# A change to a kernel

A Trainium2 kernel in raw Bass. Each change is traced through the code before it is run; then its result is given, and at the end why.

## The inputs

From the reference program:

~~~python
kernel_name = 'mk_perceiver_d1_seqx_r4_9be328'
~~~

The reference program's inputs, by name, type and shape:

~~~text
x: float32 [16, 64, 256]
ctx_1024: float32 [16, 1601, 256]
L0_xattn_Wq: float32 [256, 256]
L0_xattn_bq: float32 [256]
L0_xattn_Wk: float32 [256, 256]
L0_xattn_bk: float32 [256]
L0_xattn_Wv: float32 [256, 256]
L0_xattn_bv: float32 [256]
L0_xattn_Wo: float32 [256, 256]
L0_xattn_bo: float32 [256]
L0_attn_Wqkv: float32 [256, 768]
L0_attn_bqkv: float32 [768]
L0_attn_Wout: float32 [256, 256]
L0_attn_bout: float32 [256]
L0_ffn_wg: float32 [256, 8]
L0_ffn_W: float32 [8, 256, 256]
L0_ffn_b: float32 [8, 256]
~~~

## The kernel

This version passes the check below. Parts that the changes do not touch are left out, as marked.

~~~python
import numpy as np
import concourse.bass as bass
from concourse import mybir
from contextlib import ExitStack
P = 128
D = 256
KT = D // P
HEADS = 16
DH = D // HEADS
B = 16
SQ = 64
SK = 1601
NCH = -(-SK // P)
SKP = SK + SK % 2
LAST = SK - (NCH - 1) * P
HP = HEADS // 2
TILES = B * SQ // P
E = 8
CAP = B * SQ // E
EPS = 1e-5
VW = 66
OW = 65
NPAR = 4
NSB = 2
QSENT = 16 * 3 * 4
LANES = 4
C_ID, C_TRI, C_MASK, C_J, C_DESC, C_ROPE = 0, 128, 256, 264, 266, 274
NCONST = C_ROPE + 2 * DH
NPIECE = -(-SK // 512)
KUNITS = KT * NPIECE
VUNITS = -(-NCH // 2)
NKV = KUNITS + VUNITS
MUNITS = HP * NPIECE
NM = MUNITS + 2
KV_SLOTS = [[0, 1], [2, 3], [8, 9], [4], [5], [6], [7, 10], [11], [12], [13], [], [], [14]]
M_COUNT = [0, 0, 0, 2, 3, 3, 3, 3, 3, 4, 4, 4, 3]
M_SLOTS = [list(range(sum(M_COUNT[:k]), sum(M_COUNT[:k + 1]))) for k in range(NCH)]
PE_ORDER = "0mKm1mwWKm"
PE_FIRST = "KmR0mK1mwWKm"
DVE_ORDER = "mmpaKmKm"
DVE_FIRST = "KmmpaKmKm"
ACT_ORDER = "0K1K"
ACT_FIRST = "KR0K1K"
LOW_AT = [0, 0, 0, 0]
SHIFT_SLOT = 10
SHIFT_POS = [M_SLOTS[SHIFT_SLOT][0], NM - 1]
def q_at(hp):
    return 2 * (hp % 4) + hp // 4
def front_pos(m):
    return m + (m >= SHIFT_POS[0])
KV_POS = {u: n for n, u in enumerate(u for slot in KV_SLOTS for u in slot)}
GPS_CHUNKS = list(range(4, NCH))
DVE_CHUNKS = [k for k in range(NCH) if k not in GPS_CHUNKS]
def piece(n):
    return n * 512, min(512, SK - n * 512)
def keys_of(k):
    return k * P, (P if k < NCH - 1 else LAST)
ONES2 = float(np.array([0x3F803F80], np.uint32).view(np.float32)[0])
class Step:
    def __init__(self, i, u):
        self.i, self.u, self.par = i, u, u % 2
        self.front = i is not None or u < B
        self.attend = i is not None or 1 <= u <= B
        self.tail = i is not None or u >= 2
    def at(self, n, c):
        return n * self.u + c if self.i is None else self.i * (2 * n) + (n * self.u + c)
    def half(self, c):
        return self.u // 2 + c if self.i is None else self.i + (self.u // 2 + c)
def wait(eng, sem, step, n, c):
    if step.i is None and n * step.u + c <= 0:
        return
    assert n * step.u + c > 0
    eng.wait_ge(sem, step.at(n, c))
def run_steps(eng, emit, upto, last):
    emit(Step(None, 0))
    emit(Step(None, 1))
    with eng.Fori(0, (upto - 2) // 2) as i:
        emit(Step(i, 2))
        emit(Step(i, 3))
    for u in range(upto, last):
        emit(Step(None, u))
def last_use(k, slots_now, slots_before):
    for j in range(k - 1, -1, -1):
        if slots_now[j] == slots_now[k]:
            return j
    n = len(slots_before)
    for j in range(n - 1, -1, -1):
        if slots_before[j] == slots_now[k]:
            return j - n
    raise ValueError(k)
S_BANK = [h % NSB for h in range(2 * NCH)]
P_SLOT = [[(k + par) % NPAR for k in range(NCH)] for par in range(2)]
S_PREV = [last_use(h, S_BANK, S_BANK) for h in range(2 * NCH)]
P_PREV = [[last_use(k, P_SLOT[par], P_SLOT[1 - par]) for k in range(NCH)] for par in range(2)]
def build(nc, x, ctxT, wqT, wkT, wvT, bqk, woT, wqkv, wout, brows, wg, weT, be, consts, ones2, out):
    f32, bf16 = mybir.dt.float32, mybir.dt.bfloat16
    ALU, ACT, AX = mybir.AluOpType, mybir.ActivationFunctionType, mybir.AxisListType
    ctx = ExitStack()
    with ctx:
        def sb(name, shape, dt=f32):
            return ctx.enter_context(nc.sbuf_tensor(name, shape, dt))
        def sem(name):
            return ctx.enter_context(nc.semaphore(name))
        cst = sb("cst", [P, NCONST])
        ident, tri = cst[:, C_ID:C_ID + P], cst[:, C_TRI:C_TRI + P]
        mask8, jmask = cst[:, C_MASK:C_MASK + 8], cst[:, C_J:C_J + 2]
        desc, rope = cst[:, C_DESC:C_DESC + E], cst[:, C_ROPE:C_ROPE + 2 * DH]
        ident_bf = sb("ident_bf", [P, P], bf16)
        ones_f = sb("ones_f", [P, P])
        half_neg = sb("half_neg", [P, TILES])
        x_all = sb("x_all", [P, TILES * D])
        att_all = sb("att_all", [P, TILES * D])
# ... lines 113 to 138 left out
        qhi = [plow[0], plow[1]]
        qlo = [plow[2], plow[3]]
        qbd_hi = kstack[1][:, 0:4, :].rearrange("p a n -> p (a n)")[:, 0:B * 2 * P]\
            .rearrange("p (b t c) -> p b t c", b=B, t=KT)
        qbd_lo = kstack[1][:, 4:8, :].rearrange("p a n -> p (a n)")[:, 0:B * 2 * P]\
            .rearrange("p (b t c) -> p b t c", b=B, t=KT)
        q_dram = nc.dram_tensor("q_stacked", [B, 96, HP, P], bf16, kind="Internal").ap()
# ... lines 146 to 153 left out
        be_sb = sb("be_sb", [E, D])
        brow = sb("brow", [P, 6, D])
        we_sb = [cbuf[k][:, :, :].rearrange("p k n -> p (k n)")[:, 0:E * D] for k in range(KT)]
# ... lines 157 to 161 left out
        def carve(n):
            r = min(r for r in range(len(rooms)) if used[r] + n <= rooms[r].shape[1])
            used[r] += n
            return rooms[r][:, used[r] - n:used[r]]
        lanes = range(LANES)
# ... lines 167 to 172 left out
        vbd = [carve(2 * D).rearrange("p (b h j d) -> p b h j d", b=2, h=HP, j=2) for _ in lanes]
        rows_in = [carve(D) for _ in lanes]
        rows_T = [carve(D).rearrange("p (k n) -> p k n", k=KT) for _ in lanes]
        x_a = [carve(D) for _ in lanes]
        x_b = [carve(D) for _ in lanes]
        def lane_tiles(name, shape):
            return [sb(f"{name}_{n}", shape) for n in lanes]
        smax, ssum, srec = (lane_tiles(n, [P, HEADS]) for n in ("smax", "ssum", "srec"))
        stats, mv, ve, rs = lane_tiles("stats", [P, 6]), lane_tiles("mv", [P, 2]), lane_tiles("ve", [P, 1]), \
            lane_tiles("rs", [P, 1])
        lg, ex, eq, mask, keep, wgt = (lane_tiles(n, [P, E]) for n in ("lg", "ex", "eq", "mask", "keep", "wgt"))
        before = lane_tiles("before", [P, E])
        lmax, lneg, lsum, first, gate, spare = (lane_tiles(n, [P, 1]) for n in
                                                ("lmax", "lneg", "lsum", "first", "gate", "spare"))
        wT = lane_tiles("wT", [E, P])
        ps_kv = ctx.enter_context(nc.psum_tensor("ps_kv", [P, 2, 512], f32))
        ps_front = ctx.enter_context(nc.psum_tensor("ps_front", [P, 2, 512], f32))
        ps_score = ctx.enter_context(nc.psum_tensor("ps_score", [P, NSB, 512], f32))
        ps_out = ctx.enter_context(nc.psum_tensor("ps_out", [P, 2, 512], f32))
        bank = [[pair[:, n, :] for n in range(2)] for pair in (ps_kv, ps_front, ps_score, ps_out)]
        ld_ones = sem("ld_ones")
        ld_x, ld_c, ld_w, ld_wq, ld_b, ld_t, ld_e = (
            sem(n) for n in ("ld_x", "ld_c", "ld_w", "ld_wq", "ld_b", "ld_t", "ld_e"))
        ones_set, chain0, ve0_rdy, rs0_rdy = (sem(n) for n in ("ones_set", "chain0", "ve0_rdy", "rs0_rdy"))
        fills_set = sem("fills_set")
        h0_rdy, h0T_ps, h0T_rdy, q_ps, q_rdy, qbd_rdy, q_sent, w_rdy = (
            sem(n) for n in ("h0_rdy", "h0T_ps", "h0T_rdy", "q_ps", "q_rdy", "qbd_rdy", "q_sent", "w_rdy"))
# ... lines 200 to 210 left out
        ev = {n: sem("t_" + n) for n in (
            "att_b", "attT_ps", "attT", "o_ps", "xb", "x1", "stats1", "agg1", "var1", "rs1", "x_b",
            "h1", "h1T_ps", "h1T", "qk_ps", "qk", "v_ps", "v", "rotA", "rotB", "rot",
            "rT_ps", "rT", "kbd", "s_ps0", "s_ps1", "smax0", "smax1", "sub0", "sub1", "exp",
            "ssum", "srec", "pT_ps0", "pT_ps1", "pT", "pv_ps", "att2", "att2T_ps", "att2T",
            "w_ps", "x2", "stats2", "agg2", "var2", "rs2", "h2", "h2T_ps", "h2T",
            "lg_ps", "lg", "lmax", "lneg", "ranked", "first", "mask", "ex", "gate", "loc_ps",
            "keep", "before", "wgt", "wT_ps", "wT", "b_ps", "y0", "y", "out")}
        e_ps = [sem(f"t_e_ps{n}") for n in range(E // 2)]
        y_step = [sem(f"t_y_step{n}") for n in lanes]
        def added(group, n):
            return group * E + n
        def values(eng, group):
            return [eng.snap(group * LANES + (n + 1)) for n in lanes]
        block = ctx.enter_context(nc.Block())
        def kv_bank(step, u):
            return ps_kv[:, (KV_POS[u] + NKV * step.par) % 2, :]
        def c_high(par, k, n0, n):
            return cbuf[par][:, k, :].bitcast(bf16)[:, 2 * n0 + 1:2 * (n0 + n):2]
        def p_high(slot, c0, n):
            return prob[slot][:, :].bitcast(bf16)[:, 2 * c0 + 1:2 * (c0 + n):2]
        @block.sync
        def _(sp):
            sp.dma_start(x_all[:, :].rearrange("p (t d) -> p t d", t=TILES),
                         x.rearrange("(t p) d -> p t d", p=P)).then_inc(ld_x, 16)
            sp.dma_start(wq_sb, wqT.rearrange("(k p) n -> p k n", p=P)).then_inc(ld_wq, 16)
            sp.dma_start(cbuf[0][:, :, :], ctxT[0].rearrange("(k p) n -> p k n", p=P)).then_inc(c_loaded[0], 16)
            def steps(step):
                par = step.par
                now, nxt = step.at(1, 0), step.at(1, 2)
                wait(sp, score_done, step, 2 * NCH, -2 * NCH)
                src = q_dram[bass.ds(now, 1)] if step.i is not None else q_dram[step.u:step.u + 1]
                sp.dma_start(qstack[par][0:96, :, :], src[0]).then_inc(q_loaded, 16)
                for t in range(KT):
                    wait(sp, kv_free, step, NKV, KV_POS[NPIECE * (t + 1) - 1] + 1)
                    for r in range(4):
                        for g, src in enumerate((khigh, klow, khigh)):
                            sp.dma_start(kstack[par][32 * g:32 * g + 32, 4 * t + r, 0:SK],
                                         src[32 * r:32 * r + 32, t, 0:SK]).then_inc(k_stacked[4 * t + r], 16)
                if step.i is not None or step.u + 2 < B:
                    wait(sp, kv_done, step, NKV, NKV)
                    src = ctxT[nxt] if step.i is None else ctxT[bass.ds(nxt, 1)][0]
                    sp.dma_start(cbuf[par][:, :, :], src.rearrange("(k p) n -> p k n", p=P))\
                        .then_inc(c_loaded[par], 16)
            sp.dma_start(kstack[0][96:98, :, :].rearrange("p a n -> p (a n)").bitcast(f32), ones2).then_inc(ld_ones, 16)
            sp.wait_ge(q_ps, 4)
            sp.dma_start(cbuf[1][:, :, :], ctxT[1].rearrange("(k p) n -> p k n", p=P)).then_inc(c_loaded[1], 16)
            sp.wait_ge(qbd_rdy, 4)
            for g, parts in enumerate((qbd_hi, qbd_hi, qbd_lo)):
                for r in range(4):
                    sp.dma_start(q_dram[:, 32 * g:32 * g + 32, 2 * r:2 * r + 2, :].rearrange("b q t c -> q b (t c)"),
                                 parts[32 * r:32 * r + 32, :, :, :].rearrange("q b t c -> q b (t c)")).then_inc(q_sent, 16)
            sp.wait_ge(q_sent, QSENT)
            sp.dma_start(kstack[1][96:98, :, :].rearrange("p a n -> p (a n)").bitcast(f32), ones2).then_inc(ld_ones, 16)
            run_steps(sp, steps, B - 2, B)
            sp.wait_ge(kv_done, NKV * B)
            for k in range(KT):
                sp.dma_start(we_sb[k].rearrange("p (e n) -> p e n", e=E),
                             weT.rearrange("e (k p) n -> k p e n", p=P)[k]).then_inc(ev["out"] if k else ld_e, 16)
            with sp.Fori(0, TILES // LANES) as group:
                due = values(sp, group)
                for n in lanes:
                    row = sp.snap(group * (LANES * P) + n * P)
                    sp.wait_ge(ev["y"], due[n])
                    sp.wait_ge(ld_x, 16)
                    sp.dma_start(out[bass.ds(row, P), :], x_b[n]).then_inc(ev["out"], 16)
            sp.wait_ge(ev["out"], 16 * TILES + 16)
        @block.gpsimd
        def _(pool):
            nc.gpsimd.memset(ones_f[:, :], 1.0).then_inc(ones_set, 1)
            nc.gpsimd.memset(half_neg[:, :], -0.5).then_inc(ones_set, 1)
            pool.dma_start(cst[:, :], consts).then_inc(ld_c, 16)
            pool.dma_start(w_f[0][:, :, :], wkT.rearrange("(k p) n -> p k n", p=P)).then_inc(ld_w, 16)
            pool.dma_start(w_f[1][:, :, :], wvT.rearrange("(k p) n -> p k n", p=P)).then_inc(ld_w, 16)
            pool.dma_start(bcol[:, :, :], bqk).then_inc(ld_b, 16)
            pool.wait_ge(ones_set, 2)
            pool.wait_ge(ve0_rdy, 1)
            nc.gpsimd.tensor_tensor(rs0[:, :], ve0[:, :], half_neg[:, :], ALU.pow).then_inc(rs0_rdy, 1)
            pool.dma_start(wo_sb[:, :, :], woT.rearrange("(k p) n -> p k n", p=P)).then_inc(ld_t, 16)
            pool.dma_start(wqkv_sb[:, :, :], wqkv.rearrange("(k p) n -> p k n", p=P)).then_inc(ld_t, 16)
            pool.dma_start(wout_sb[:, :, :], wout.rearrange("(k p) n -> p k n", p=P)).then_inc(ld_t, 16)
            pool.dma_start(wg_sb[:, :, :], wg.rearrange("(k p) n -> p k n", p=P)).then_inc(ld_t, 16)
            pool.dma_start(be_sb[:, :], be).then_inc(ld_t, 16)
            pool.dma_start(brow[:, :, :].rearrange("p a n -> p (a n)"), brows.partition_broadcast(P)).then_inc(ld_t, 16)
            def low_context(par, quarter):
                for k in (quarter // 2,):
                    for a, n in (((0, 801), (801, 800))[quarter % 2],):
                        nc.gpsimd.tensor_tensor(clow[par][:, k, a:a + n], cbuf[par][:, k, a:a + n],
                                                c_high(par, k, a, n), ALU.subtract).then_inc(clow_done, 1)
            pool.wait_ge(c_loaded[0], 16)
            for quarter in range(4):
                low_context(0, quarter)
            def steps(step):
                par = step.par
                if step.i is not None or step.u + 1 < B:
                    pool.wait_ge(c_loaded[1 - par], ctx_value(step))
                    wait(pool, kv_done, step, NKV, 0)
                    for quarter in range(4):
                        if LOW_AT[quarter] == 0 or not step.attend:
                            low_context(1 - par, quarter)
                if step.attend:
                    b = 1 - par
                    for nth, k in enumerate(GPS_CHUNKS):
                        if step.i is not None or step.u + 1 < B:
                            for quarter in range(4):
                                if nth and LOW_AT[quarter] == nth:
                                    low_context(1 - par, quarter)
                        _, n = keys_of(k)
                        slot = P_SLOT[b][k]
                        wait(pool, exp_done, step, 2 * NCH, 2 * k + 2 - 2 * NCH)
                        wait(pool, pv_done, step, NCH, P_PREV[b][k] + 1 - NCH)
                        nc.gpsimd.tensor_tensor(plow[slot][0:n, :], prob[slot][0:n, :], p_high(slot, 0, HP * P)[0:n],
                                                ALU.subtract).then_inc(plow_gps, 1)
            def ctx_value(step):
                if step.i is None:
                    return 16 * ((step.u + 1) // 2 + 1)
                return step.i * 16 + 16 * ((step.u + 1) // 2 + 1)
            run_steps(pool, steps, B - 2, B + 2)
            with pool.Fori(0, TILES // LANES) as group:
                due = values(pool, group)
                for a in ("1", "2"):
                    for n in lanes:
                        pool.wait_ge(ev["var" + a], due[n])
                        nc.gpsimd.tensor_tensor(rs[n][:, :], ve[n][:, :], half_neg[:, 0:1], ALU.pow)\
                            .then_inc(ev["rs" + a], 1)
        @block.tensor
        def _(pe):
            pe.wait_ge(ld_c, 16)
# ... lines 339 to 378 left out
            def max_scores(step, m):
                par = step.par
                hp, n = divmod(m, NPIECE)
                n0, nn = piece(n)
                bank_free(step, front_pos(m))
                if n == 0:
                    wait(pe, k_stacked[hp], step, 48, 48)
                if m == 0:
                    wait(pe, q_loaded, step, 16, 16)
                nc.tensor.matmul(ps_front[:, front_pos(m) % 2, 0:nn], qstack[par][0:96, q_at(hp), :], kstack[par][0:96, hp, n0:n0 + nn],
                                 start=True, stop=True).then_inc(m_done, 1)
            def bank_free(step, pos, back=0):
                pos, back = (pos - 2, back) if pos >= 2 else (pos - 2 + NM, back + 1)
                if pos in SHIFT_POS:
                    wait(pe, shift_copied, step, 2, SHIFT_POS.index(pos) + 1 - 2 * back)
                else:
                    wait(pe, m_free, step, MUNITS, pos - (pos > SHIFT_POS[0]) + 1 - MUNITS * back)
            def shift_rows(step, half, back):
                wait(pe, shift_ready, step, 2, half + 1 - 2 * back)
                bank_free(step, SHIFT_POS[half], back)
                for j in range(4):
                    mm = nc.tensor.matmul(ps_front[96:98, SHIFT_POS[half] % 2, j * P:(j + 1) * P],
                                          mparts[:, 4 * half + j, :], ident_bf[:, :], start=True, stop=True,
                                          tile_position=(0, 96))
                mm.then_inc(shift_done, 1)
# ... lines 404 to 438 left out
                def weigh_part(k, half):
                    if k >= 2 and step.attend:
                        weigh(step, k - 2, 1, half)
                    if k < 2 and step.tail:
                        weigh(step, NCH - 2 + k, 2, half)
# ... lines 444 to 465 left out
            run_steps(pe, steps, B, B + 2)
            def transposes(dst, src, need, done, value):
                pe.wait_ge(ev[need], value)
                for j in range(src.shape[1] // P):
                    mm = nc.tensor.transpose(dst[:, j * P:(j + 1) * P], src[:, j * P:(j + 1) * P], ident)
                mm.then_inc(ev[done], 1)
            def product(dst, lhsT, rhs, done):
                for k in range(KT):
                    mm = nc.tensor.matmul(dst, lhsT[:, k, :], rhs(k), start=(k == 0), stop=(k == KT - 1))
                mm.then_inc(done, 1)
            pe.wait_ge(ld_t, 16 * 6)
            pe.wait_ge(ld_e, 16)
            pe.wait_ge(ev["out"], 16)
            pe.wait_ge(ones_set, 2)
            with pe.Fori(0, TILES // LANES) as group:
                due = values(pe, group)
                for n in lanes:
                    transposes(bank[n][0], rows_in[n], "att_b", "attT_ps", due[n])
                for n in lanes:
                    pe.wait_ge(ev["attT"], due[n])
# ... lines 486 to 522 left out
                    pe.wait_ge(ev["h2T"], due[n])
                    product(bank[n][0][:, 0:E], rows_T[n], lambda k: wg_sb[:, k, :], ev["lg_ps"])
                for n in lanes:
                    pe.wait_ge(ev["mask"], due[n])
                    pe.wait_ge(ev["before"], due[n])
                    nc.tensor.matmul(bank[n][1][:, 0:E], tri, mask[n][:, :], start=True, stop=False)
                    nc.tensor.matmul(bank[n][1][:, 0:E], ones_f[:, :], before[n][:, :], start=False, stop=True)\
                        .then_inc(ev["loc_ps"], 1)
                for n in lanes:
                    pe.wait_ge(ev["wgt"], due[n])
                    nc.tensor.transpose(bank[n][0][0:E, 0:P], wgt[n][:, :], ident).then_inc(ev["wT_ps"], 1)
                for n in lanes:
                    pe.wait_ge(ev["wT"], due[n])
                    nc.tensor.matmul(bank[n][1][:, 0:D], wT[n][:, :], be_sb[:, :], start=True, stop=True)\
                        .then_inc(ev["b_ps"], 1)
                for e2 in range(E // 2):
                    for n in lanes:
                        if e2 == 1:
                            pe.wait_ge(ev["y0"], due[n])
                        elif e2 > 1:
                            pe.wait_ge(y_step[n], added(group, 2 * (e2 - 1)))
                        product(bank[n][e2 % 2], rows_T[n], lambda k: we_sb[k][:, 2 * e2 * D:2 * (e2 + 1) * D], e_ps[e2])
        @block.scalar
        def _(act):
            for t in range(TILES):
                act.wait_ge(h0T_ps, t + 1)
                for k, hT in enumerate((h0T, h0T2)):
                    cp = nc.scalar.copy(hT[:, t * P:(t + 1) * P], ps_front[:, t % 2, k * P:(k + 1) * P])
                cp.then_inc(h0T_rdy, 1)
            def high_part(step, u):
                par = step.par
                wait(act, kv_done, step, NKV, KV_POS[u] + 1)
                if u < KUNITS:
                    t, n = divmod(u, NPIECE)
                    n0, nn = piece(n)
                    if n == 0:
                        for r in range(4):
                            wait(act, k_stacked[4 * t + r], step, 48, 0)
                    nc.scalar.activation(khigh[:, t, n0:n0 + nn], kv_bank(step, u)[:, 0:nn], ACT.Identity,
                                         bias=bcol[:, 1, t:t + 1]).then_inc(high_done, 1)
                else:
                    c0 = 2 * (u - KUNITS)
                    nch = min(2, NCH - c0)
                    rows = P if c0 + nch < NCH else LAST
                    if u == KUNITS:
                        wait(act, pv_done, step, NCH, -NCH)
                    nc.scalar.copy(vstack[par][0:rows, c0:c0 + nch, :, 0:32],
                                   kv_bank(step, u)[0:rows, 0:nch * D].rearrange("p (c h d) -> p c h d", c=nch, h=HP))\
                        .then_inc(high_done, 1)
            def exponentials(step, h):
                k, e = divmod(h, 2)
                b = 1 - step.par
                _, nn = keys_of(k)
                slot = P_SLOT[b][k]
                wait(act, score_done, step, 2 * NCH, h + 1 - 2 * NCH)
                if e == 0:
                    wait(act, pv_done, step, NCH, P_PREV[b][k] + 1 - NCH)
                nc.scalar.activation(prob[slot][0:nn, e * 512:e * 512 + 512], ps_score[0:nn, S_BANK[h], :], ACT.Exp)\
                    .then_inc(exp_done, 1)
            def copy_shift(step, half, back):
                wait(act, shift_done, step, 2, half + 1 - 2 * back)
                nc.scalar.copy(qstack[(step.par + back) % 2][96:98, half::2, :],
                               ps_front[96:98, SHIFT_POS[half] % 2, :].rearrange("p (h c) -> p h c", h=4))\
                    .then_inc(shift_copied, 1)
# ... lines 587 to 602 left out
            def evacuate(dst, src, need, done, value):
                act.wait_ge(ev[need], value)
                nc.scalar.copy(dst, src).then_inc(ev[done], 1)
            def transposed(src_bank, name, due):
                for n in lanes:
                    evacuate(flat3(rows_T[n]), bank[n][src_bank][:, 0:D], name + "T_ps", name + "T", due[n])
            with act.Fori(0, TILES // LANES) as group:
# ... lines 610 to 614 left out
                for n in lanes:
                    for g in range(2):
                        act.wait_ge(ev[f"sub{g}"], due[n])
                        e = nc.scalar.activation(sc[n][:, g, :], sc[n][:, g, :], ACT.Exp)
                    e.then_inc(ev["exp"], 1)
                for n in lanes:
                    for g in range(2):
                        act.wait_ge(ev[f"pT_ps{g}"], due[n])
                        cp = nc.scalar.copy(flat3(pT[n])[:, g * 512:(g + 1) * 512], bank[n][g])
                    cp.then_inc(ev["pT"], 1)
                transposed(1, "att2", due)
                transposed(1, "h2", due)
                for n in lanes:
                    act.wait_ge(ev["lneg"], due[n])
                    nc.scalar.activation(ex[n][:, :], lg[n][:, :], ACT.Exp, bias=lneg[n][:, :], accum_out=lsum[n][:, :])\
                        .then_inc(ev["ex"], 1)
                for n in lanes:
                    evacuate(wT[n][:, :], bank[n][0][0:E, 0:P], "wT_ps", "wT", due[n])
        @block.vector
        def _(dve):
            count = [0]
            def link(ins):
                count[0] += 1
                ins.then_inc(chain0, 1)
                dve.wait_ge(chain0, count[0])
            for p in range(2):
                nc.vector.memset(vstack[p][:, :, :, 64:66], 1.0).then_inc(fills_set, 1)
            dve.wait_ge(ld_x, 16)
            for t in range(TILES):
# ... lines 644 to 672 left out
            link(last)
            for o in range(KT):
                last = nc.vector.tensor_copy(qhi[o][:, :], qT[o][:, :])
            link(last)
            for o in range(KT):
                last = nc.vector.tensor_tensor(qlo[o][:, :], qT[o][:, :], qhi[o][:, :], ALU.subtract)
            link(last)
            for o in range(KT):
                for src, dst in ((qhi[o], qbd_hi), (qlo[o], qbd_lo)):
                    for j in range(2):
                        last = nc.vector.tensor_scalar(dst[:, :, o, j * SQ:(j + 1) * SQ],
                                                       src[:, :].rearrange("p (b q) -> p b q", b=B), jmask[:, j:j + 1], None,
                                                       ALU.mult)
                    last.then_inc(qbd_rdy, 1)
            nc.vector.memset(before[0][:, :], 0.0).then_inc(ev["before"], 1)
            def low_prob(step, k):
                b = 1 - step.par
                _, nn = keys_of(k)
                slot = P_SLOT[b][k]
                wait(dve, exp_done, step, 2 * NCH, 2 * k + 2 - 2 * NCH)
                wait(dve, pv_done, step, NCH, P_PREV[b][k] + 1 - NCH)
                nc.vector.tensor_tensor(plow[slot][0:nn, :], prob[slot][0:nn, :], p_high(slot, 0, HP * P)[0:nn],
                                        ALU.subtract).then_inc(plow_dve, 1)
            def low_part(step, u):
                par = step.par
# ... lines 698 to 714 left out
            def maximum(step, m):
                hp, n = divmod(m, NPIECE)
                _, nn = piece(n)
                wait(dve, m_done, step, MUNITS, m + 1)
                nc.vector.reduce_max(maxes[:, hp, n:n + 1], ps_front[:, front_pos(m) % 2, 0:nn], AX.X).then_inc(m_free, 1)
                if m % (MUNITS // 2) == MUNITS // 2 - 1:
                    shift(step, m // (MUNITS // 2))
            def shift(step, half):
                hps = slice(4 * half, 4 * half + 4)
                wait(dve, m_free, step, MUNITS, (half + 1) * (MUNITS // 2))
                if half == 0:
                    wait(dve, shift_done, step, 2, 0)
                nc.vector.tensor_reduce(negmax[:, hps], maxes[:, hps, :], AX.X, ALU.max, negate=True).then_inc(max_done, 1)
                wait(dve, max_done, step, 4, 2 * half + 1)
                nc.vector.tensor_copy(mparts[:, hps, 0], negmax[:, hps]).then_inc(max_done, 1)
                wait(dve, max_done, step, 4, 2 * half + 2)
                nc.vector.tensor_tensor(mparts[:, hps, 1], negmax[:, hps], mparts[:, hps, 0], ALU.subtract)\
                    .then_inc(shift_ready, 1)
# ... lines 733 to 759 left out
            run_steps(dve, steps, B, B + 2)
            def tt(out_, a, b, op, done, value, need=()):
                for name in need:
                    dve.wait_ge(ev[name], value)
                nc.vector.tensor_tensor(out_, a, b, op).then_inc(ev[done], 1)
            def normalise(a, src_ev, due, group):
                for n in lanes:
                    dve.wait_ge(ev[src_ev], due[n])
                    nc.vector.bn_stats(stats[n][:, :], x_a[n]).then_inc(ev["stats" + a], 1)
                for n in lanes:
                    dve.wait_ge(ev["stats" + a], due[n])
                    nc.vector.tensor_copy(spare[n][:, :], x_a[n][:, 0:1])
                    nc.vector.bn_aggr(mv[n][:, :], stats[n][:, :]).then_inc(ev["agg" + a], 1)
                for n in lanes:
                    dve.wait_ge(ev["agg" + a], due[n])
                    nc.vector.tensor_scalar_add(ve[n][:, :], mv[n][:, 1:2], EPS).then_inc(ev["var" + a], 1)
                if a == "1":
                    dve.wait_ge(ev["out"], group * (16 * LANES) + 16)
                    for n in lanes:
                        tt(x_b[n], x_a[n], brow[:, 5, :], ALU.add, "x_b", due[n])
                for n in lanes:
                    dve.wait_ge(ev["rs" + a], due[n])
                    nc.vector.tensor_scalar(rows_in[n], x_a[n], mv[n][:, 0:1], rs[n][:, :], ALU.subtract, ALU.mult)\
                        .then_inc(ev["h" + a], 1)
            heads = lambda a: a.rearrange("p (h d) -> p h d", d=DH)
            by_key = lambda a: a.rearrange("p (h k) -> p h k", h=8)
            dve.wait_ge(ld_t, 16 * 6)
            dve.wait_ge(att_done, 2 * B)
            for n in lanes:
                nc.vector.memset(vbd[n][:, :, :, :, :], 0.0).then_inc(fills_set, 1)
            dve.wait_ge(fills_set, 2 + LANES)
            with dve.Fori(0, TILES // LANES) as group:
                due = values(dve, group)
                for n in lanes:
                    col = dve.snap(group * (LANES * D) + n * D)
                    tt(rows_in[n], att_all[:, bass.ds(col, D)], brow[:, 0, :], ALU.add, "att_b", due[n])
                    tt(x_a[n], x_all[:, bass.ds(col, D)], brow[:, 1, :], ALU.add, "xb", due[n])
                for n in lanes:
                    tt(x_a[n], bank[n][1][:, 0:D], x_a[n], ALU.add, "x1", due[n], ("xb", "o_ps"))
                normalise("1", "x1", due, group)
                for n in lanes:
                    tt(qk[n], bank[n][0], brow[:, 2:4, :].rearrange("p a n -> p (a n)"), ALU.add, "qk", due[n], ("qk_ps",))
                for n in lanes:
                    qh, rh = heads(qk[n]), heads(rot[n])
                    tt(rh[:, :, 0:8], qh[:, :, 0:8], qh[:, :, 1:DH:2], ALU.subtract, "rotA", due[n], ("qk",))
                    tt(rh[:, :, 8:DH], qh[:, :, 8:DH], qh[:, :, 0:DH:2], ALU.add, "rotB", due[n])
                for n in lanes:
                    dve.wait_ge(ev["rotA"], due[n])
                    dve.wait_ge(ev["rotB"], due[n])
                    for a in range(2):
                        part = heads(rot[n][:, a * D:(a + 1) * D])
                        tab = rope[:, a * DH:(a + 1) * DH].unsqueeze(1).to_broadcast([P, HEADS, DH])
                        last = nc.vector.tensor_tensor(part, part, tab, ALU.mult)
                    last.then_inc(ev["rot"], 1)
                for n in lanes:
                    dve.wait_ge(ev["v_ps"], due[n])
                    for b in range(2):
                        rows = slice(64 * b, 64 * b + 64)
                        for j in range(2):
                            vin = bank[n][1][rows, 0:D].rearrange("p (h j d) -> p h j d", h=HP, j=2)[:, :, j, :]
                            bin_ = brow[rows, 4, :].rearrange("p (h j d) -> p h j d", h=HP, j=2)[:, :, j, :]
                            last = nc.vector.tensor_tensor(vbd[n][64 * j:64 * j + 64, b, :, j, :], vin, bin_, ALU.add)
                    last.then_inc(ev["v"], 1)
                for n in lanes:
                    dve.wait_ge(ev["rT"], due[n])
# ... lines 825 to 849 left out
                       ALU.mult, "att2", due[n], ("srec", "pv_ps"))
                for n in lanes:
                    tt(x_a[n], bank[n][0][:, 0:D], x_b[n], ALU.add, "x2", due[n], ("x_b", "w_ps"))
                normalise("2", "x2", due, group)
                for n in lanes:
                    dve.wait_ge(ev["lg_ps"], due[n])
                    nc.vector.tensor_copy(lg[n][:, :], bank[n][0][:, 0:E]).then_inc(ev["lg"], 1)
                for n in lanes:
                    dve.wait_ge(ev["lg"], due[n])
                    nc.vector.reduce_max(lmax[n][:, :], lg[n][:, :], AX.X).then_inc(ev["lmax"], 1)
                for n in lanes:
                    dve.wait_ge(ev["lmax"], due[n])
# ... lines 862 to 867 left out
                for n in lanes:
                    dve.wait_ge(ev["first"], due[n])
                    nc.vector.tensor_scalar(mask[n][:, :], desc, first[n][:, :], None, ALU.is_equal).then_inc(ev["mask"], 1)
                for n in lanes:
                    if n == LANES - 1:
# ... lines 873 to 877 left out
                    nc.vector.reciprocal(gate[n][:, :], lsum[n][:, :]).then_inc(ev["gate"], 1)
                for n in lanes:
                    dve.wait_ge(ev["loc_ps"], due[n])
                    nc.vector.scalar_tensor_tensor(keep[n][:, :], bank[n][1][:, 0:E], float(CAP), mask[n][:, :], ALU.is_lt,
                                                   ALU.mult).then_inc(ev["keep"], 1)
                for n in lanes:
                    dve.wait_ge(ev["keep"], due[n])
                    dve.wait_ge(ev["gate"], due[n])
                    nc.vector.tensor_scalar(wgt[n][:, :], keep[n][:, :], gate[n][:, :], None, ALU.mult)\
                        .then_inc(ev["wgt"], 1)
                for n in lanes:
                    tt(x_b[n], bank[n][1][:, 0:D], x_a[n], ALU.add, "y0", due[n], ("b_ps",))
                for e in range(E):
                    for n in lanes:
                        if e % 2 == 0:
                            dve.wait_ge(e_ps[e // 2], due[n])
                        if e == 0:
                            dve.wait_ge(ev["y0"], due[n])
                        else:
                            dve.wait_ge(y_step[n], added(group, e))
                        nc.vector.scalar_tensor_tensor(x_b[n], bank[n][e // 2 % 2][:, (e % 2) * D:(e % 2 + 1) * D],
                                                       wgt[n][:, e:e + 1], x_b[n], ALU.mult, ALU.add)\
                            .then_inc(y_step[n], 1)
                for n in lanes:
                    dve.wait_ge(y_step[n], added(group, E))
                    nc.vector.tensor_copy(spare[n][:, :], x_b[n][:, 0:1]).then_inc(ev["y"], 1)
_INS = ["x", "ctxT", "wqT", "wkT", "wvT", "bqk", "woT", "wqkv", "wout", "brows", "wg", "weT", "be", "consts", "ones2"]
def shape_constants():
# ... lines 906 to 918 left out
def kernel(**inputs):
# ... lines 920 to 939 left out
    for name in _INS:
        v = _np.ascontiguousarray(arrays[name])
        ins[f"in_{name}"] = v
        args.append(nc.dram_tensor(f"in_{name}", v.shape, _mybir.dt.from_np(v.dtype), kind="ExternalInput").ap())
    args.append(nc.dram_tensor("out_0", (B * SQ, D), _mybir.dt.float32, kind="ExternalOutput").ap())
# ... lines 945 to 948 left out
~~~

## The check

Each version is built for the chip and then run in the instruction-level simulator with its race detector on. The run must end, and the outputs must be finite and agree with the reference within bounds. A version can fail by a data race, a semaphore race, a deadlock, NaN or inf, wrong values, a read of memory that it has not written, or a refusal by the build. The simulator fills memory that was never written with NaN and refuses most reads of bytes that still belong to an earlier tile.

## Change 1, to the kernel above

~~~diff
--- before.py
+++ after.py
@@ -37,7 +37,7 @@
 M_SLOTS = [list(range(sum(M_COUNT[:k]), sum(M_COUNT[:k + 1]))) for k in range(NCH)]
 PE_ORDER = "0mKm1mwWKm"
 PE_FIRST = "KmR0mK1mwWKm"
-DVE_ORDER = "mmpaKmKm"
+DVE_ORDER = "mpammKmK"
 DVE_FIRST = "KmmpaKmKm"
 ACT_ORDER = "0K1K"
 ACT_FIRST = "KR0K1K"
@@ -190,7 +190,7 @@
         ps_score = ctx.enter_context(nc.psum_tensor("ps_score", [P, NSB, 512], f32))
         ps_out = ctx.enter_context(nc.psum_tensor("ps_out", [P, 2, 512], f32))
         bank = [[pair[:, n, :] for n in range(2)] for pair in (ps_kv, ps_front, ps_score, ps_out)]
-        ld_ones = sem("ld_ones")
+        ld_ones, qhi_rdy, qbd_hi_rdy = sem("ld_ones"), sem("qhi_rdy"), sem("qbd_hi_rdy")
         ld_x, ld_c, ld_w, ld_wq, ld_b, ld_t, ld_e = (
             sem(n) for n in ("ld_x", "ld_c", "ld_w", "ld_wq", "ld_b", "ld_t", "ld_e"))
         ones_set, chain0, ve0_rdy, rs0_rdy = (sem(n) for n in ("ones_set", "chain0", "ve0_rdy", "rs0_rdy"))
@@ -220,8 +220,11 @@
         y_step = [sem(f"t_y_step{n}") for n in lanes]
         def added(group, n):
             return group * E + n
-        def values(eng, group):
-            return [eng.snap(group * LANES + (n + 1)) for n in lanes]
+        locations = lambda n: bank[n][1][:, 0:E]
+        weights_T = lambda n: bank[n][1][0:E, P:2 * P]
+        biases = lambda n: bank[n][1][:, D:2 * D]
+        def values(eng, group, ahead=0):
+            return [eng.snap(group * LANES + (n + 1 + ahead)) for n in lanes]
         block = ctx.enter_context(nc.Block())
         def kv_bank(step, u):
             return ps_kv[:, (KV_POS[u] + NKV * step.par) % 2, :]
@@ -255,7 +258,8 @@
             sp.dma_start(kstack[0][96:98, :, :].rearrange("p a n -> p (a n)").bitcast(f32), ones2).then_inc(ld_ones, 16)
             sp.wait_ge(q_ps, 4)
             sp.dma_start(cbuf[1][:, :, :], ctxT[1].rearrange("(k p) n -> p k n", p=P)).then_inc(c_loaded[1], 16)
-            sp.wait_ge(qbd_rdy, 4)
+            sp.wait_ge(qbd_hi_rdy, 2)
+            sp.wait_ge(qbd_rdy, 2)
             for g, parts in enumerate((qbd_hi, qbd_hi, qbd_lo)):
                 for r in range(4):
                     sp.dma_start(q_dram[:, 32 * g:32 * g + 32, 2 * r:2 * r + 2, :].rearrange("b q t c -> q b (t c)"),
@@ -326,13 +330,26 @@
                     return 16 * ((step.u + 1) // 2 + 1)
                 return step.i * 16 + 16 * ((step.u + 1) // 2 + 1)
             run_steps(pool, steps, B - 2, B + 2)
+            def inverse_root(n, a, due):
+                pool.wait_ge(ev["var" + a], due[n])
+                nc.gpsimd.tensor_tensor(rs[n][:, :], ve[n][:, :], half_neg[:, 0:1], ALU.pow).then_inc(ev["rs" + a], 1)
+            pool.wait_ge(ld_t, 16 * 6)
             with pool.Fori(0, TILES // LANES) as group:
                 due = values(pool, group)
-                for a in ("1", "2"):
-                    for n in lanes:
-                        pool.wait_ge(ev["var" + a], due[n])
-                        nc.gpsimd.tensor_tensor(rs[n][:, :], ve[n][:, :], half_neg[:, 0:1], ALU.pow)\
-                            .then_inc(ev["rs" + a], 1)
+                for n in lanes:
+                    pool.wait_ge(ev["y0"], due[n])
+                    col = pool.snap(group * (LANES * D) + n * D)
+                    nc.gpsimd.tensor_tensor(rows_in[n], att_all[:, bass.ds(col, D)], brow[:, 0, :], ALU.add)\
+                        .then_inc(ev["att_b"], 1)
+                    nc.gpsimd.tensor_tensor(x_a[n], x_all[:, bass.ds(col, D)], brow[:, 1, :], ALU.add).then_inc(ev["xb"], 1)
+                for n in lanes:
+                    inverse_root(n, "1", due)
+                pool.wait_ge(ev["out"], group * (16 * LANES) + 16)
+                for n in lanes:
+                    pool.wait_ge(ev["x1"], due[n])
+                    nc.gpsimd.tensor_tensor(x_b[n], x_a[n], brow[:, 5, :], ALU.add).then_inc(ev["x_b"], 1)
+                for n in lanes:
+                    inverse_root(n, "2", due)
         @block.tensor
         def _(pe):
             pe.wait_ge(ld_c, 16)
@@ -473,12 +490,15 @@
                 for k in range(KT):
                     mm = nc.tensor.matmul(dst, lhsT[:, k, :], rhs(k), start=(k == 0), stop=(k == KT - 1))
                 mm.then_inc(done, 1)
+            def experts(n, pair):
+                product(bank[n][pair % 2], rows_T[n], lambda k: we_sb[k][:, 2 * pair * D:2 * (pair + 1) * D], e_ps[pair])
             pe.wait_ge(ld_t, 16 * 6)
             pe.wait_ge(ld_e, 16)
             pe.wait_ge(ev["out"], 16)
             pe.wait_ge(ones_set, 2)
             with pe.Fori(0, TILES // LANES) as group:
                 due = values(pe, group)
+                y0_due = values(pe, group, LANES)
                 for n in lanes:
                     transposes(bank[n][0], rows_in[n], "att_b", "attT_ps", due[n])
                 for n in lanes:
@@ -523,25 +543,27 @@
                     pe.wait_ge(ev["h2T"], due[n])
                     product(bank[n][0][:, 0:E], rows_T[n], lambda k: wg_sb[:, k, :], ev["lg_ps"])
                 for n in lanes:
+                    pe.wait_ge(ev["lg"], due[n])
+                    experts(n, 0)
+                for n in lanes:
                     pe.wait_ge(ev["mask"], due[n])
                     pe.wait_ge(ev["before"], due[n])
-                    nc.tensor.matmul(bank[n][1][:, 0:E], tri, mask[n][:, :], start=True, stop=False)
-                    nc.tensor.matmul(bank[n][1][:, 0:E], ones_f[:, :], before[n][:, :], start=False, stop=True)\
+                    nc.tensor.matmul(locations(n), tri, mask[n][:, :], start=True, stop=False)
+                    nc.tensor.matmul(locations(n), ones_f[:, :], before[n][:, :], start=False, stop=True)\
                         .then_inc(ev["loc_ps"], 1)
                 for n in lanes:
                     pe.wait_ge(ev["wgt"], due[n])
-                    nc.tensor.transpose(bank[n][0][0:E, 0:P], wgt[n][:, :], ident).then_inc(ev["wT_ps"], 1)
+                    nc.tensor.transpose(weights_T(n), wgt[n][:, :], ident).then_inc(ev["wT_ps"], 1)
                 for n in lanes:
                     pe.wait_ge(ev["wT"], due[n])
-                    nc.tensor.matmul(bank[n][1][:, 0:D], wT[n][:, :], be_sb[:, :], start=True, stop=True)\
-                        .then_inc(ev["b_ps"], 1)
-                for e2 in range(E // 2):
+                    nc.tensor.matmul(biases(n), wT[n][:, :], be_sb[:, :], start=True, stop=True).then_inc(ev["b_ps"], 1)
+                for pair in range(1, E // 2):
                     for n in lanes:
-                        if e2 == 1:
-                            pe.wait_ge(ev["y0"], due[n])
-                        elif e2 > 1:
-                            pe.wait_ge(y_step[n], added(group, 2 * (e2 - 1)))
-                        product(bank[n][e2 % 2], rows_T[n], lambda k: we_sb[k][:, 2 * e2 * D:2 * (e2 + 1) * D], e_ps[e2])
+                        if pair == 1:
+                            pe.wait_ge(ev["y0"], y0_due[n])
+                        else:
+                            pe.wait_ge(y_step[n], added(group, 2 * (pair - 1)))
+                        experts(n, pair)
         @block.scalar
         def _(act):
             for t in range(TILES):
@@ -549,6 +571,13 @@
                 for k, hT in enumerate((h0T, h0T2)):
                     cp = nc.scalar.copy(hT[:, t * P:(t + 1) * P], ps_front[:, t % 2, k * P:(k + 1) * P])
                 cp.then_inc(h0T_rdy, 1)
+            act.wait_ge(qhi_rdy, 1)
+            for o in range(KT):
+                for j in range(2):
+                    cp = nc.scalar.activation(qbd_hi[:, :, o, j * SQ:(j + 1) * SQ],
+                                              qhi[o][:, :].rearrange("p (b q) -> p b q", b=B), ACT.Copy,
+                                              scale=jmask[:, j:j + 1])
+                cp.then_inc(qbd_hi_rdy, 1)
             def high_part(step, u):
                 par = step.par
                 wait(act, kv_done, step, NKV, KV_POS[u] + 1)
@@ -629,7 +658,7 @@
                     nc.scalar.activation(ex[n][:, :], lg[n][:, :], ACT.Exp, bias=lneg[n][:, :], accum_out=lsum[n][:, :])\
                         .then_inc(ev["ex"], 1)
                 for n in lanes:
-                    evacuate(wT[n][:, :], bank[n][0][0:E, 0:P], "wT_ps", "wT", due[n])
+                    evacuate(wT[n][:, :], weights_T(n), "wT_ps", "wT", due[n])
         @block.vector
         def _(dve):
             count = [0]
@@ -673,17 +702,17 @@
             link(last)
             for o in range(KT):
                 last = nc.vector.tensor_copy(qhi[o][:, :], qT[o][:, :])
-            link(last)
+            last.then_inc(qhi_rdy, 1)
+            dve.wait_ge(qhi_rdy, 1)
             for o in range(KT):
                 last = nc.vector.tensor_tensor(qlo[o][:, :], qT[o][:, :], qhi[o][:, :], ALU.subtract)
             link(last)
             for o in range(KT):
-                for src, dst in ((qhi[o], qbd_hi), (qlo[o], qbd_lo)):
-                    for j in range(2):
-                        last = nc.vector.tensor_scalar(dst[:, :, o, j * SQ:(j + 1) * SQ],
-                                                       src[:, :].rearrange("p (b q) -> p b q", b=B), jmask[:, j:j + 1], None,
-                                                       ALU.mult)
-                    last.then_inc(qbd_rdy, 1)
+                for j in range(2):
+                    last = nc.vector.tensor_scalar(qbd_lo[:, :, o, j * SQ:(j + 1) * SQ],
+                                                   qlo[o][:, :].rearrange("p (b q) -> p b q", b=B), jmask[:, j:j + 1], None,
+                                                   ALU.mult)
+                last.then_inc(qbd_rdy, 1)
             nc.vector.memset(before[0][:, :], 0.0).then_inc(ev["before"], 1)
             def low_prob(step, k):
                 b = 1 - step.par
@@ -762,48 +791,39 @@
                 for name in need:
                     dve.wait_ge(ev[name], value)
                 nc.vector.tensor_tensor(out_, a, b, op).then_inc(ev[done], 1)
-            def normalise(a, src_ev, due, group):
-                for n in lanes:
-                    dve.wait_ge(ev[src_ev], due[n])
-                    nc.vector.bn_stats(stats[n][:, :], x_a[n]).then_inc(ev["stats" + a], 1)
-                for n in lanes:
-                    dve.wait_ge(ev["stats" + a], due[n])
-                    nc.vector.tensor_copy(spare[n][:, :], x_a[n][:, 0:1])
-                    nc.vector.bn_aggr(mv[n][:, :], stats[n][:, :]).then_inc(ev["agg" + a], 1)
-                for n in lanes:
-                    dve.wait_ge(ev["agg" + a], due[n])
-                    nc.vector.tensor_scalar_add(ve[n][:, :], mv[n][:, 1:2], EPS).then_inc(ev["var" + a], 1)
-                if a == "1":
-                    dve.wait_ge(ev["out"], group * (16 * LANES) + 16)
-                    for n in lanes:
-                        tt(x_b[n], x_a[n], brow[:, 5, :], ALU.add, "x_b", due[n])
-                for n in lanes:
-                    dve.wait_ge(ev["rs" + a], due[n])
-                    nc.vector.tensor_scalar(rows_in[n], x_a[n], mv[n][:, 0:1], rs[n][:, :], ALU.subtract, ALU.mult)\
-                        .then_inc(ev["h" + a], 1)
+            def moments(n, a, src_ev, due):
+                dve.wait_ge(ev[src_ev], due[n])
+                nc.vector.bn_stats(stats[n][:, :], x_a[n]).then_inc(ev["stats" + a], 1)
+                dve.wait_ge(ev["stats" + a], due[n])
+                nc.vector.tensor_copy(spare[n][:, :], x_a[n][:, 0:1])
+                nc.vector.bn_aggr(mv[n][:, :], stats[n][:, :]).then_inc(ev["agg" + a], 1)
+                dve.wait_ge(ev["agg" + a], due[n])
+                nc.vector.tensor_scalar_add(ve[n][:, :], mv[n][:, 1:2], EPS).then_inc(ev["var" + a], 1)
+            def normalised(n, a, due):
+                dve.wait_ge(ev["rs" + a], due[n])
+                nc.vector.tensor_scalar(rows_in[n], x_a[n], mv[n][:, 0:1], rs[n][:, :], ALU.subtract, ALU.mult)\
+                    .then_inc(ev["h" + a], 1)
             heads = lambda a: a.rearrange("p (h d) -> p h d", d=DH)
             by_key = lambda a: a.rearrange("p (h k) -> p h k", h=8)
             dve.wait_ge(ld_t, 16 * 6)
             dve.wait_ge(att_done, 2 * B)
             for n in lanes:
-                nc.vector.memset(vbd[n][:, :, :, :, :], 0.0).then_inc(fills_set, 1)
-            dve.wait_ge(fills_set, 2 + LANES)
+                nc.vector.memset(vbd[n][:, :, :, :, :], 0.0).then_inc(ev["y0"], 1)
+            dve.wait_ge(ev["y0"], LANES)
             with dve.Fori(0, TILES // LANES) as group:
                 due = values(dve, group)
-                for n in lanes:
-                    col = dve.snap(group * (LANES * D) + n * D)
-                    tt(rows_in[n], att_all[:, bass.ds(col, D)], brow[:, 0, :], ALU.add, "att_b", due[n])
-                    tt(x_a[n], x_all[:, bass.ds(col, D)], brow[:, 1, :], ALU.add, "xb", due[n])
+                y0_due = values(dve, group, LANES)
                 for n in lanes:
                     tt(x_a[n], bank[n][1][:, 0:D], x_a[n], ALU.add, "x1", due[n], ("xb", "o_ps"))
-                normalise("1", "x1", due, group)
+                    moments(n, "1", "x1", due)
+                    if n:
+                        normalised(n - 1, "1", due)
+                normalised(LANES - 1, "1", due)
                 for n in lanes:
                     tt(qk[n], bank[n][0], brow[:, 2:4, :].rearrange("p a n -> p (a n)"), ALU.add, "qk", due[n], ("qk_ps",))
-                for n in lanes:
                     qh, rh = heads(qk[n]), heads(rot[n])
                     tt(rh[:, :, 0:8], qh[:, :, 0:8], qh[:, :, 1:DH:2], ALU.subtract, "rotA", due[n], ("qk",))
                     tt(rh[:, :, 8:DH], qh[:, :, 8:DH], qh[:, :, 0:DH:2], ALU.add, "rotB", due[n])
-                for n in lanes:
                     dve.wait_ge(ev["rotA"], due[n])
                     dve.wait_ge(ev["rotB"], due[n])
                     for a in range(2):
@@ -811,7 +831,6 @@
                         tab = rope[:, a * DH:(a + 1) * DH].unsqueeze(1).to_broadcast([P, HEADS, DH])
                         last = nc.vector.tensor_tensor(part, part, tab, ALU.mult)
                     last.then_inc(ev["rot"], 1)
-                for n in lanes:
                     dve.wait_ge(ev["v_ps"], due[n])
                     for b in range(2):
                         rows = slice(64 * b, 64 * b + 64)
@@ -850,7 +869,10 @@
                        ALU.mult, "att2", due[n], ("srec", "pv_ps"))
                 for n in lanes:
                     tt(x_a[n], bank[n][0][:, 0:D], x_b[n], ALU.add, "x2", due[n], ("x_b", "w_ps"))
-                normalise("2", "x2", due, group)
+                    moments(n, "2", "x2", due)
+                    if n:
+                        normalised(n - 1, "2", due)
+                normalised(LANES - 1, "2", due)
                 for n in lanes:
                     dve.wait_ge(ev["lg_ps"], due[n])
                     nc.vector.tensor_copy(lg[n][:, :], bank[n][0][:, 0:E]).then_inc(ev["lg"], 1)
@@ -878,7 +900,7 @@
                     nc.vector.reciprocal(gate[n][:, :], lsum[n][:, :]).then_inc(ev["gate"], 1)
                 for n in lanes:
                     dve.wait_ge(ev["loc_ps"], due[n])
-                    nc.vector.scalar_tensor_tensor(keep[n][:, :], bank[n][1][:, 0:E], float(CAP), mask[n][:, :], ALU.is_lt,
+                    nc.vector.scalar_tensor_tensor(keep[n][:, :], locations(n), float(CAP), mask[n][:, :], ALU.is_lt,
                                                    ALU.mult).then_inc(ev["keep"], 1)
                 for n in lanes:
                     dve.wait_ge(ev["keep"], due[n])
@@ -886,13 +908,13 @@
                     nc.vector.tensor_scalar(wgt[n][:, :], keep[n][:, :], gate[n][:, :], None, ALU.mult)\
                         .then_inc(ev["wgt"], 1)
                 for n in lanes:
-                    tt(x_b[n], bank[n][1][:, 0:D], x_a[n], ALU.add, "y0", due[n], ("b_ps",))
+                    tt(x_b[n], biases(n), x_a[n], ALU.add, "y0", due[n], ("b_ps",))
                 for e in range(E):
                     for n in lanes:
                         if e % 2 == 0:
                             dve.wait_ge(e_ps[e // 2], due[n])
                         if e == 0:
-                            dve.wait_ge(ev["y0"], due[n])
+                            dve.wait_ge(ev["y0"], y0_due[n])
                         else:
                             dve.wait_ge(y_step[n], added(group, e))
                         nc.vector.scalar_tensor_tensor(x_b[n], bank[n][e // 2 % 2][:, (e % 2) * D:(e % 2 + 1) * D],
~~~

### Trace

1. The diff, in order.
- `DVE_ORDER` becomes "mpammKmK".
- New semaphores `qhi_rdy` and `qbd_hi_rdy`.
- Helpers `locations` (bank 1, columns 0:8), `weights_T` (bank 1, 128:256), `biases` (bank 1, 256:512), and `values` with `ahead`.
- SP waits on `qbd_hi_rdy` 2 and `qbd_rdy` 2.
- Pool takes over the `att_b`, `xb` and `x_b` additions, with waits on `y0`, `out`, `x1`, `ld_t`.
- PE gets `experts`, issues pair 0 early, and waits on `y0_due` for pair 1.
- ACT builds `qbd_hi` and evacuates `weights_T`.
- DVE keeps only `qbd_lo`; `normalise` becomes `moments` and `normalised`; the vbd memsets increment `y0` instead of `fills_set`; the qk, rot and v loops are merged per lane.

2. `DVE_ORDER`. Old and new strings both hold four m, two K, one p, one a, so no count changes. Can the order stall? In a chunk PE issues m0 K0 m1 m2 K1 m3, and DVE takes m0 p a m1 m2 K0 m3 K1. PE's m2 needs the bank of m0 free and m3 that of m1; both come earlier on DVE. K1 on PE needs the kv unit two back, which DVE released in the preceding chunk. DVE's m3 needs PE's m3, which needs none of the DVE's later entries by the printed waits. `steps` is partly left out, so the remainder is not visible; no cycle appears.

3. Query split. DVE writes both `qhi`, and the second copy increments `qhi_rdy`; VectorE is a FIFO, so both are complete at 1. ACT waits 1, writes `qbd_hi` in two pairs and increments `qbd_hi_rdy` twice. DVE increments `qbd_rdy` twice. SP's waits of 2 and 2 match. Operands are bf16 in SBUF with a [P,1] scale, legal on ScalarE. `jmask` comes from `cst`; DVE read it in the old code, but its `ld_c` wait lies in left-out lines, so ACT's ordering through `qhi_rdy` cannot be confirmed in full. `qhi` is `plow[0:2]`, rewritten after `exp_done`, which ACT increments later in its queue. Nothing is found.

4. `fills_set` and `y0`. The old wait 2+LANES is gone; `vstack` fills still give 2. The vbd memsets give `y0` 1..4, and DVE waits 4. In group 0 lane n the y0 addition brings it to 5+n. `y0_due[n]` = 0*4+n+1+4 = 5+n; in group 1 it is 9+n. PE's and DVE's waits match. Only DVE increments it.

5. Pool, group 0: waits `y0` ≥ 1..4, each after DVE has passed `att_done` 2*B. That covers `att_all` and the reuse of carved room. `brow` is covered by `pool.wait_ge(ld_t, 16 * 6)`. `x_all` was loaded before all of this. All operands are SBUF, legal on GpSimd.

6. Pool, group 1: waits `y0` ≥ 5+n, which is met by group 0's y0 addition of lane n. `x_a[n]` is last read by that addition, so its rewriting is safe. `rows_in[n]` was last read by PE's h2 transpose, which lies before `h2T`, `mask` and `b_ps` of the lane, so it is safe too. `x_b[n]` is rewritten only after `out` ≥ 80 and `x1`; the group 0 stores are done there.

7. What did `att_b` protect besides `rows_in`? In the old code DVE issued the `att_b` addition of group 1 after all its group 0 expert additions, so `att_b` ≥ 5 also told PE that the bank reads were over. Now Pool increments it once `y0` is 5, which is before the first expert addition of lane 0. Is there another wait that orders PE?

8. PE, end of group 0. Pair 2 writes `bank[n][0]` after y_step[n] ≥ 2. Pair 3 writes `bank[n][1]` after `y_step[n], added(0, 4)` = 4, so only e = 0..3 are known done. DVE then reads `bank[n][0]` for e = 4 and 5 and `bank[n][1]` for e = 6 and 7. PE goes straight to group 1: `transposes(bank[n][0], rows_in[n], "att_b", "attT_ps", due[n])`, whose only wait is `pe.wait_ge(ev[need], value)` with value 5 for lane 0. The lines between the loop head and this call are printed and hold only the two `values` calls.

9. Can `att_b` = 5 imply e = 5 of lane 0 in another way? Pool's prior waits in group 0 are `y0` 1..4, `var1`, `out` 16, `x1`, `var2`; all precede the experts. Pool's `y0` 5 precedes e = 0. PE's last `y_step` wait is 4 for lane 3. None reaches e = 4 or 5. `Fori` runs per engine and the raw code places no barrier in it. So PE's transpose write to bank[0][0] and DVE's `scalar_tensor_tensor` read of bank[0][0] for e = 4, 5 are unordered. Both use the same bank and quadrants; the Trainium skill's PSUM page says such a pair of engines must be semaphore-guarded by bank and quadrant.

10. Is it reachable in time? After y_step[3] reaches 4, PE has only pair 3 of the last lane left, while DVE has eight additions of e = 4, 5 over four lanes. Pool's additions for lane 0 may be finished much earlier. The overlap is plausible, and the missing edge exists on every schedule. The o projection into `bank[n][1]` then waits on `attT`, an ACT copy of the transpose, which likewise carries no edge from e = 6, 7.

11. Early pair 0. It writes `bank[n][0]` after `lg` of the lane, which is after DVE's read of the logits, with `rows_T` still h2. The three regions in bank 1 follow `h2T`, `mask`, `wgt`, `wT`; `wgt` follows the `keep` read, `wT` follows ACT's read, and pair 1 follows `y0`. Each accumulation there is closed before the next start, so clearing the bank's bits harms nothing. These close.

12. DVE merge. `moments` waits `stats` and `agg` per lane; `normalised(n - 1)` needs `rs` from Pool, which depends on `var` of lane n-1 already issued. Pool's x_b comes after its four `inverse_root` calls, and DVE needs x_b only at x2. The merged v addition waits on `v_ps` per lane; PE's order there is left out, and qk and v of a lane could be issued in separate loops without needing `rot` of earlier lanes first. No cycle is shown.

13. Weighing: the first sure fault is the lost ordering from DVE's group 0 expert reads to PE's group 1 transpose, since `att_b` moved to Pool. The race detector should report it at PSUM bank[0][0], before any value is compared. Possible faults in left-out lines rank below. The forecast is a data race.

Verdict before the run: it fails with a data race (chance of passing: 6 in 100).

### Result

The version failed with a data race.

~~~text
PsumBankConflict: PSUM bank conflict (core 0): PE WRITE(ps_kv) and the earlier DVE READ(ps_kv) both use PSUM bank 0, partitions 0-31, and nothing orders them: the earlier instruction is DVE instruction #1215 and engine PE is only synchronized with DVE instructions through #1214.
Prior Instruction I-5987 : DVE TensorScalarPtr wait:S[t_y_step0]>=R[DVE_tmp_5984] out=[dt.float32@khigh_set:[[1602, 128], [1, 256]]] in=[dt.float32@ps_kv_set:[[1024, 128], [1, 256]], dt.float32@wgt_0_set+4:[[8, 128], [1, 1]], dt.float32@khigh_set:[[1602, 128], [1, 256]]] op0=AluOpType.mult reverse0=False op1=AluOpType.add reverse1=False apply_transpose=False is_tensor_scalar_addr=False is_scalar_tensor_tensor=True is_tensor_tensor_scan=False negate_second_output=False  update:S[t_y_step0]++1
Current Instruction I-3535 :  PE Matmult wait:S[t_att_b]>=R[PE_tmp_3532] out=[dt.float32@ps_kv_set:[[1024, 128], [1, 128]]] in=[dt.float32@cst_set:[[306, 128], [1, 128]], dt.float32@kstack0_set+6144:[[6408, 128], [1, 128]]] start_tensor_calc=True stop_tensor_calc=True is_transpose=True tile_size=(128, 128) tile_position=(0, 0) 
~~~

## Trying a fix

Steps 8 and 9 found this fault. PE's I-3535 is the group 1 transpose of lane 0, waiting on `t_att_b`; DVE's I-5987 (#1215) is a group 0 expert read of PSUM bank 0. PE is synchronized only through #1214, so it needs a per-lane `y_step` wait.

~~~diff
--- before.py
+++ after.py
@@ -501,4 +501,5 @@
                 y0_due = values(pe, group, LANES)
                 for n in lanes:
+                    pe.wait_ge(y_step[n], added(group, 0))
                     transposes(bank[n][0], rows_in[n], "att_b", "attT_ps", due[n])
                 for n in lanes:
~~~

The wait asks 0 in group 0 and 8 in group 1, when all eight expert reads of the lane are done, so it also covers `bank[n][1]` before the output projection. Those reads need only pairs that PE issued earlier, so no cycle arises. Pool keeps its early additions. The remaining risk is a group 1 fault in left-out lines or a wait value of zero held in a register; both look small. Chance of passing: 88 in 100.

The patched version passed the check.

The run confirms that the added wait closes the reported pair, and that a wait for 0 in group 0 builds; the patched version was not run on a chip. The patch cures the fault and keeps Pool's early additions. It gives up overlapping a lane's transpose with its e = 6 and 7 additions, which use bank 1. A `y_step[n]` wait in Pool before the `att_b` addition could serve too, but Pool's group 1 additions would then start only after the lane's expert additions.

## Why change 1 failed

The deciding rule, that two engines on one PSUM bank and quadrant need a semaphore between them, comes from the Trainium skill's page on PSUM. Before the change DVE itself incremented `att_b`, after all its expert additions of the previous group, so its queue order protected these reads.

A chip does not arbitrate: overlap raises `PSUM_COLLISION` and can give wrong data, and a transpose that lands first overwrites products not yet read. The run does not show whether the two accesses would overlap in time on a chip.

The trace in hindsight. Steps 7 to 9 decided it and hold. Recounted: `added(0, 4)` is 4, `y0_due` is 5+n and then 9+n, and `out` in group 1 is 64 + 16 = 80. Step 10's remark on e = 6 and 7 is the same missing edge; the repair closes it too, since it waits for all eight additions. Steps 2, 3 and 12 rested partly on left-out lines (`steps`, the wait on `ld_c`, PE's order for v). The patched version keeps those changes and passes the simulator, so they raise no objection there; on a chip they are not run.

To carry over. When an operation and its semaphore increment move from one engine to another, list what the old engine's queue order made that increment prove, such as finished PSUM reads of the previous loop trip. Check that each waiting engine still gets that from some other wait.
